# A change to a kernel

A Trainium2 kernel in Tile for eight cores. Each change is traced through the code before it is run; then its result is given, and at the end why.

## The inputs

From the reference program:

~~~python
kernel_name = 'mk_adaln_ffn_d1_seqx_r8_3f3190'
~~~

The reference program's inputs, by name, type and shape, before any split over the cores:

~~~text
x: bfloat16 [8, 256, 128]
cond_8: bfloat16 [8, 8]
L0_cond_skill_gate: bfloat16 [8, 128, 512]
L0_cond_skill_up: bfloat16 [8, 128, 512]
L0_cond_skill_down: bfloat16 [8, 512, 128]
L0_cond_shared_gate: bfloat16 [128, 512]
L0_cond_shared_up: bfloat16 [128, 512]
L0_cond_shared_down: bfloat16 [512, 128]
L0_ffn_shared_w1: bfloat16 [256, 128]
L0_ffn_shared_w2: bfloat16 [128, 256]
L0_ffn_expert_w1: bfloat16 [8, 256, 128]
L0_ffn_expert_w2: bfloat16 [8, 128, 256]
L0_ffn_router_w: bfloat16 [8, 128]
L0_ffn_ln_gamma: bfloat16 [128]
L0_ffn_ln_beta: bfloat16 [128]
~~~

## The kernel

This version passes the check below.

~~~python
from concourse import bass, mybir
from concourse.libnrt import ArmIdentity
from concourse.masks import make_identity
from concourse.kernels.custom_comms.operand import get_peer_info
BF = mybir.dt.bfloat16
F32 = mybir.dt.float32
U32 = mybir.dt.uint32
ACT = mybir.ActivationFunctionType
ALU = mybir.AluOpType
AX = mybir.AxisListType
ENG = mybir.EngineType
CORES = ("core_a", "core_b", "hbm")
def input_shard_spec():
    return {
        "x": (CORES, None, None),
        "cond_8": (CORES, None),
        "L0_ffn_expert_w1": (CORES, None, None),
        "L0_ffn_expert_w2": (CORES, None, None),
        "L0_ffn_shared_w1": (CORES, None),
        "L0_ffn_shared_w2": (CORES, None),
    }
def kernel(tc, ins, outs):
    nc = tc.nc
    ins = {k: v[:] for k, v in ins.items()}
    out = outs[0][:]
    PE, V, S, G, SP = nc.tensor, nc.vector, nc.scalar, nc.gpsimd, nc.sync
    skill = [ins["L0_cond_skill_" + n] for n in ("gate", "up", "down")]
    shared = [ins["L0_cond_shared_" + n] for n in ("gate", "up", "down")]
    arms = {}
    for k in range(128):
        a = ArmIdentity(k, n=128)
        arms[a.logical] = a
    with (
        tc.sbuf_pool(name="c", bufs=1) as cp,
        tc.sbuf_pool(name="w", bufs=4) as wp,
        tc.psum_pool(name="ps", bufs=2) as ps,
        tc.psum_pool(name="pa", bufs=1) as pa,
    ):
        wall = cp.tile([128, 8, 512], BF, name="wall")
        wall2 = cp.tile([128, 8, 64], BF, name="wall2")
        wloc = cp.tile([128, 512], BF, name="wloc")
        wloc2 = cp.tile([128, 64], BF, name="wloc2")
        osb = [cp.tile([128, 128], BF, name=f"osb{t}") for t in range(2)]
        gath = [cp.tile([32, 8, 4, 128], BF, name=f"gath{t}") for t in range(2)]
        own = cp.tile([32, 2, 4, 128], BF, name="own")
        lg = cp.tile([128, 8], BF, name="lg")
        x_sb = cp.tile([128, 256], BF, name="x_sb")
        raw = cp.tile([128, 768], BF, name="raw")
        mw = [[cp.tile([128, 512], BF, name=f"m{m}{n}") for n in "gud"] for m in range(3)]
        rw = cp.tile([128, 128], BF, name="rw")
        gam = cp.tile([128, 128], BF, name="gam")
        bet = cp.tile([128, 128], BF, name="bet")
        one = cp.tile([128, 128], BF, name="one")
        sm = cp.tile([128, 4], F32, name="sm")
        ident = cp.tile([128, 128], BF, name="ident")
        ident2 = cp.tile([128, 128], BF, name="ident2")
        iota = cp.tile([128, 8], U32, name="iota")
        mhalf = cp.tile([128, 1], F32, name="mhalf")
        warm = cp.tile([128, 1], F32, name="warm")
        qa = cp.tile([128, 768], BF, name="qa")
        qb = cp.tile([128, 768], BF, name="qb")
        wz = cp.tile([128, 512], BF, name="wz")
        cn = cp.tile([128, 4], F32, name="cn")
        sel = cp.tile([128, 6, 128], BF, name="sel")
        with tc.manual_schedule(engines={ENG.PE, ENG.DVE, ENG.Activation, ENG.Pool, ENG.SP}):
            make_identity(nc, ident[:])
            G.iota(iota[:], [[1, 8]], base=0, channel_multiplier=0)
            G.memset(mhalf[:], -0.5)
            G.dma_start(out=raw[0:32, 512:640], in_=ins["L0_ffn_shared_w1"])
            G.dma_start(out=raw[32:48, 512:768], in_=ins["L0_ffn_shared_w2"])
            SP.dma_start(out=lg[:], in_=ins["cond_8"].broadcast_to([128, 8]))
            SP.dma_start(out=x_sb[:], in_=ins["x"][0].rearrange("(p t) d -> p (t d)", t=2))
            SP.dma_start(out=raw[:, 0:256], in_=ins["L0_ffn_expert_w1"][0].rearrange("(p j) d -> p (j d)", j=2))
            SP.dma_start(out=mw[2][0][:], in_=shared[0])
            SP.dma_start(out=raw[:, 256:512], in_=ins["L0_ffn_expert_w2"][0])
            SP.dma_start(out=mw[2][1][:], in_=shared[1])
            V.memset(warm[:], 0.0)
            V.memset(wz[:].bitcast(U32), 0)
            V.memset(raw[0:32, 640:768], 0.0)
            V.memset(cn[:, 0:1], 0.5 / 256)
            V.memset(cn[:, 1:2], -0.5 / 256)
            V.memset(cn[0:32, 0:1], 0.5 / 128)
            V.memset(cn[0:32, 1:2], -0.5 / 128)
            V.memset(sm[:], 0.0)
            V.memset(one[:], 1.0)
            V.memset(sel[:].bitcast(U32), 0)
            V.memset(bet[:].bitcast(U32), 0)
            V.memset(rw[:].bitcast(U32), 0)
            V.memset(qa[:, 512:768].bitcast(U32), 0)
            V.memset(qb[:, 512:768].bitcast(U32), 0)
            cctx = tc.collective(
                replica_groups=[list(range(8))], shared_outs=[wall[:], wall2[:], gath[0][:], gath[1][:]], sems=4
            )
            with cctx as cc:
                s_w, s_w2, s_o = cc.sems[0], cc.sems[1], cc.sems[2:]
                S.activation(warm[:], warm[:], ACT.Gelu_apprx_tanh)
                mx = cp.tile([128, 8], BF, name="mx")
                ix = cp.tile([128, 8], U32, name="ix")
                df = cp.tile([128, 1], F32, name="df")
                th = cp.tile([128, 1], F32, name="th")
                wt = cp.tile([128, 2], F32, name="wt")
                V.max(out=mx[:], in_=lg[:])
                V.max_index(out=ix[:], in_max=mx[:], in_values=lg[:])
                V.tensor_tensor(out=df[:], in0=mx[:, 0:1], in1=mx[:, 1:2], op=ALU.subtract)
                def skill_src(n, v):
                    src = skill[n][bass.ds(v, 1)]
                    return (
                        src.rearrange("o h i -> (o h) i") if n < 2
                        else src.rearrange("o (p c) h -> (o p) (c h)", c=4)
                    )
                for e, eng in ((0, SP), (1, G)):
                    v = eng.value_load(ix[0:1, e : e + 1], min_val=0, max_val=7)
                    for n in range(3):
                        if e == 0 and n == 2:
                            SP.dma_start(out=rw[0:8, :], in_=ins["L0_ffn_router_w"])
                            SP.dma_start(out=bet[0:1, :], in_=ins["L0_ffn_ln_beta"].unsqueeze(0))
                            SP.dma_start(out=mw[2][2][:], in_=shared[2].rearrange("(p c) h -> p (c h)", c=4))
                        eng.dma_start(out=mw[e][n][:], in_=skill_src(n, v))
                SP.dma_start(out=gam[:], in_=ins["L0_ffn_ln_gamma"].unsqueeze(0).broadcast_to([128, 128]))
                wps = pa.tile([128, 512], F32, name="wps", tag="f")
                def spin(n, cols=512):
                    for _ in range(n):
                        PE.matmul(wps[:, :cols], lhsT=wz[:, 0:128], rhs=wz[:, :cols], start=True, stop=True)
                spin(5)
                xT = cp.tile([128, 256], BF, name="xT")
                ptx = pa.tile([128, 2, 128], BF, name="ptx", tag="pt")
                for t in range(2):
                    PE.transpose(ptx[:, t, :], x_sb[:, t * 128 : (t + 1) * 128], ident[:])
                hp = cp.tile([128, 4], F32, name="hp")
                hn = cp.tile([128, 4], F32, name="hn")
                junk = cp.tile([128, 256], BF, name="junk")
                def q_half(lo, hi, c):
                    V.tensor_scalar(hp[:, lo:hi], sm[:, lo:hi], c, 0.5e-5, ALU.mult, ALU.max)
                    V.tensor_scalar(hn[:, lo:hi], sm[:, lo:hi], -c, -0.5e-5, ALU.mult, ALU.min)
                def q_cmp(i, neg, W=V):
                    lo, hi = ((0, 128), (128, 256), (256, 512), (512, 768))[i]
                    P = 48 if i == 3 else 128
                    q, h, op = ((qa, hp, ALU.is_gt), (qb, hn, ALU.is_lt))[neg]
                    W.tensor_scalar(q[:P, lo:hi], raw[:P, lo:hi], h[:P, i : i + 1], h[:P, i : i + 1], op, ALU.mult)
                def q_mm(out_ap, sl, r0=0, r1=128):
                    for k, q in enumerate((qa, qb)):
                        PE.matmul(out_ap, lhsT=q[:, sl], rhs=ident2[:, r0:r1], start=(k == 0), stop=(k == 1))
                y = {}
                hids = {}
                gps, ups, gas, ubs = {}, {}, {}, {}
                def mm_g(m, t):
                    gps[m, t] = gp = ps.tile([128, 4, 128], F32, name="gp", tag="g")
                    for c in range(4):
                        PE.matmul(
                            gp[:, c, :], lhsT=mw[m][0][:, c:512:4], rhs=xT[:, t * 128 : (t + 1) * 128], start=True, stop=True
                        )
                def mm_u(m, t):
                    ups[m, t] = up = (ps if t or m == 2 else pa).tile(
                        [128, 4, 128], F32, name="up", tag="u" if t or m == 2 else ("y1", "f")[m]
                    )
                    for c in range(4):
                        PE.matmul(
                            up[:, c, :], lhsT=mw[m][1][:, c:512:4], rhs=xT[:, t * 128 : (t + 1) * 128], start=True, stop=True
                        )
                def gelu(m, t):
                    gas[m, t] = ga = wp.tile([128, 512], BF, name="ga", bufs=6)
                    S.activation(ga[:], gps[m, t][:].rearrange("p a b -> p (a b)"), ACT.Gelu_apprx_tanh)
                def ucopy(m, t):
                    ubs[m, t] = ub = wp.tile([128, 512], BF, name="ub", bufs=1)
                    S.activation(ub[:], ups[m, t][:].rearrange("p a b -> p (a b)"), ACT.Copy, scale=wt[:, m : m + 1])
                def mul(m, t, part=None):
                    if part in (None, 0):
                        hids[m, t] = wp.tile([128, 512], BF, name="hid", bufs=6)
                    c = slice(0, 512) if part is None else slice(part * 256, part * 256 + 256)
                    hv = hids[m, t][:, c]
                    u = ups[m, t][:].rearrange("p a b -> p (a b)")[:, c]
                    if (m, t) in ubs:
                        V.tensor_tensor(out=hv, in0=gas[m, t][:, c], in1=ubs[m, t][:, c], op=ALU.mult)
                    elif m == 2:
                        V.tensor_tensor(out=hv, in0=gas[m, t][:, c], in1=u, op=ALU.mult)
                    else:
                        V.scalar_tensor_tensor(hv, gas[m, t][:, c], wt[:, m : m + 1], u, ALU.mult, ALU.mult)
                def down(m, t, cs=(0, 1, 2, 3)):
                    if t not in y:
                        y[t] = pa.tile([128, 128], F32, name=f"y{t}", tag=f"y{t}")
                    for c in cs:
                        k = slice(c * 128, (c + 1) * 128)
                        PE.matmul(
                            y[t][:], lhsT=hids[m, t][:, k], rhs=mw[m][2][:, k],
                            start=(m == 2 and c == 0), stop=(m == 1 and c == 3),
                        )
                V.tensor_scalar(ident2[:], ident[:], 2.0, None, ALU.mult)
                V.tensor_reduce(
                    sm[:, 0:2], raw[:, 0:256].rearrange("p (j d) -> p j d", j=2), AX.X, ALU.add,
                    apply_absolute_value=True,
                )
                for t in range(2):
                    S.copy(
                        xT[:, t * 128 : (t + 1) * 128].rearrange("d (f e q) -> d e q f", f=2, e=2),
                        ptx[:, :, t * 64 : (t + 1) * 64].rearrange("d e (q f) -> d e q f", f=2),
                    )
                S.activation(junk[:48, :], raw[:48, 512:768], ACT.Abs, accum_out=sm[:48, 3:4])
                S.activation(junk[:], raw[:, 256:512], ACT.Abs, accum_out=sm[:, 2:3])
                S.activation(th[:], df[:], ACT.Tanh, scale=0.5)
                q_half(0, 2, 0.5 / 128)
                q_cmp(0, 0)
                q_cmp(0, 1)
                q_cmp(1, 0)
                q_cmp(1, 1)
                q_half(2, 3, 0.5 / 256)
                mm_g(2, 0)
                gelu(2, 0)
                mm_g(2, 1)
                gelu(2, 1)
                mm_u(2, 0)
                mm_u(2, 1)
                q_cmp(2, 1)
                q_cmp(2, 0)
                pq = pa.tile([128, 2, 128], F32, name="pq", tag="pt")
                hq = (hp, ALU.mult, 0.5e-5, ALU.max), (hn, ALU.mult, -0.5e-5, ALU.min)
                for k, (h, op0, lim, op1) in enumerate(hq):
                    G.tensor_scalar(h[:, 3:4], sm[:, 3:4], cn[:, k : k + 1], lim, op0, op1)
                q_cmp(3, 0, G)
                for j in range(2):
                    q_mm(pq[:, j, :], slice(j * 128, (j + 1) * 128))
                S.copy(wloc[:, 0:256], pq[:].rearrange("p a b -> p (a b)"))
                V.tensor_scalar(wt[:, 0:1], th[:], 0.5, 0.5, ALU.mult, ALU.add)
                mul(2, 0)
                mul(2, 1)
                V.tensor_scalar(wt[:, 1:2], th[:], -0.5, 0.5, ALU.mult, ALU.add)
                mm_g(0, 0)
                gelu(0, 0)
                pqb = pa.tile([128, 2, 128], F32, name="pqb", tag="y0")
                for j in range(2):
                    q_mm(pqb[:, j, :], slice(256 + j, 512, 2))
                mm_u(0, 0)
                S.copy(wloc[:, 256:512], pqb[:].rearrange("p a b -> p (a b)"))
                inc = cc.remote_dma_broadcast_einops(wall[:], wloc[:], remote_sem=s_w, repeat="R p f -> S p R f")
                q_cmp(3, 1, G)
                mm_g(1, 0)
                gelu(1, 0)
                mul(0, 0)
                mm_u(1, 0)
                mul(1, 0)
                mm_g(0, 1)
                gelu(0, 1)
                mm_u(0, 1)
                mul(0, 1)
                mm_g(1, 1)
                gelu(1, 1)
                mm_u(1, 1)
                rwp = pa.tile([128, 72], F32, name="rwp", tag="pt")
                PE.matmul(rwp[:, 64:72], lhsT=rw[:], rhs=ident[:, 0:8], start=True, stop=True)
                down(2, 0)
                down(0, 0)
                down(1, 0)
                rwT = cp.tile([128, 8], BF, name="rwT")
                S.copy(rwT[:], rwp[:, 64:72])
                ucopy(1, 1)
                q_mm(rwp[:, 0:48], slice(512, 640), 0, 48)
                q_mm(rwp[:, 48:64], slice(640, 768), 32, 48)
                down(2, 1)
                down(0, 1)
                st = cp.tile([128, 2, 6], F32, name="st")
                mv = cp.tile([128, 2, 2], F32, name="mv")
                ve = cp.tile([128, 2], F32, name="ve")
                rs = cp.tile([128, 2], F32, name="rs")
                cen = cp.tile([128, 2, 128], BF, name="cen")
                dg = cp.tile([128, 2, 128], BF, name="dg")
                hT = [cp.tile([128, 128], BF, name=f"hT{t}") for t in range(2)]
                gm = cp.tile([128, 2], F32, name="gm")
                oh = cp.tile([128, 2, 8], U32, name="oh")
                dgt = cp.tile([128, 2, 128], BF, name="dgt")
                def ln_stats(t):
                    V.bn_stats(st[:, t, :], y[t][:])
                    V.bn_aggr(mv[:, t, :], st[:, t, :])
                def ln_pow(t):
                    V.tensor_scalar(ve[:, t : t + 1], mv[:, t, 1:2], 1e-5, None, ALU.add)
                    G.tensor_tensor(out=rs[:, t : t + 1], in0=ve[:, t : t + 1], in1=mhalf[:], op=ALU.pow)
                def ln_cen(t):
                    V.scalar_tensor_tensor(cen[:, t, :], y[t][:], mv[:, t, 0:1], gam[:], ALU.subtract, ALU.mult)
                def ln_diag(t):
                    V.tensor_scalar(dg[:, t, :], ident[:], rs[:, t : t + 1], None, ALU.mult)
                pth = {}
                def ln_beta(t):
                    pth[t] = pa.tile([128, 128], F32, name=f"pth{t}", tag=("pt", "y1")[t])
                    PE.matmul(pth[t][:], lhsT=bet[:], rhs=one[:], start=True, stop=False)
                def ln_out(t):
                    p = pth[t]
                    PE.matmul(p[:], lhsT=cen[:, t, :], rhs=dg[:, t, :], start=False, stop=True)
                    (S.copy if t == 0 else V.tensor_copy)(hT[t][:], p[:])
                def router(t):
                    lp = pa.tile([128, 8], F32, name=f"lp{t}", tag="pt")[:]
                    m8, d8, t8, n8, e8 = (cp.tile([128, 8], F32, name=f"{n}{t}") for n in ("m8", "d8", "t8", "n8", "e8"))
                    i8 = cp.tile([128, 8], U32, name=f"i8{t}")
                    ss = cp.tile([128, 2], F32, name=f"ss{t}")
                    PE.matmul(lp, lhsT=hT[t][:], rhs=rwT[:], start=True, stop=True)
                    yield
                    V.max(out=m8[:], in_=lp)
                    yield
                    V.max_index(out=i8[:], in_max=m8[:], in_values=lp)
                    yield
                    V.tensor_tensor(out=d8[:], in0=lp, in1=m8[:, 0:1].broadcast_to([128, 8]), op=ALU.subtract)
                    S.activation(t8[:], d8[:], ACT.Tanh, scale=0.5)
                    yield
                    V.tensor_tensor(out=oh[:, t, :], in0=iota[:], in1=i8[:, 0:1].broadcast_to([128, 8]), op=ALU.is_equal)
                    yield
                    V.tensor_scalar(n8[:], t8[:], -1.0, 1.0, ALU.mult, ALU.add)
                    yield
                    V.reciprocal(n8[:], n8[:])
                    yield
                    V.scalar_tensor_tensor(e8[:], t8[:], 1.0, n8[:], ALU.add, ALU.mult, accum_out=ss[:, 0:1])
                    yield
                    V.reciprocal(gm[:, t : t + 1], ss[:, 0:1])
                    yield
                    G.tensor_scalar(dgt[:, t, :], ident[:], gm[:, t : t + 1], None, ALU.mult)
                    yield
                sv, ops = {}, {}
                zi = [0]
                def w1_of(e, j):
                    if e == 8:
                        return wsh[:, j * 128 : (j + 1) * 128]
                    return wall[:, e, j * 128 : (j + 1) * 128]
                def w2_of(e, j):
                    if e == 8:
                        return wall2[:, :, 32 + 16 * j : 48 + 16 * j]
                    return wall[:, e, 256 + j * 128 : 384 + j * 128]
                def zbank():
                    n = zi[0]
                    zi[0] += 1
                    return (pa if n % 3 == 2 else ps).tile([128, 2, 2, 128], F32, name="zp", tag=("g", "g", "y0")[n % 3])
                def ffn1(t, *es, split=False):
                    zp = zbank()
                    for k, e in enumerate(es):
                        for j in range(2):
                            PE.matmul(zp[:, k, j, :], lhsT=w1_of(e, j), rhs=hT[t][:], start=True, stop=True)
                    silu([(t, e) for e in es], zp, split)
                def shared1():
                    zp = zbank()
                    for t in range(2):
                        for j in range(2):
                            PE.matmul(zp[:, t, j, :], lhsT=w1_of(8, j), rhs=hT[t][:], start=True, stop=True)
                    silu([(0, 8), (1, 8)], zp)
                def silu(keys, zp, split=False):
                    s = wp.tile([128, 2, 2, 128], BF, name="s", bufs=10)
                    n = len(keys)
                    for c in [slice(k, k + 1) for k in range(n)] if split else [slice(0, n)]:
                        S.activation(s[:, c].rearrange("p a b c -> p (a b c)"), zp[:, c].rearrange("p a b c -> p (a b c)"), ACT.Silu)
                    for k, key in enumerate(keys):
                        sv[key] = s[:, k]
                fin = {}
                oi = [0]
                def fin_start(t):
                    fin[t] = pa.tile([128, 128], F32, name=f"fin{t}", tag=("f", "pt")[t])
                    PE.matmul(fin[t][:], lhsT=xT[:, t * 128 : (t + 1) * 128], rhs=ident[:], start=True, stop=False)
                def ffn2(t, *es):
                    n = oi[0]
                    oi[0] += 1
                    op = (pa if n % 3 == 2 else ps).tile([128, 2, 128], F32, name="op", tag=("u", "u", "y1")[n % 3])
                    for k, e in enumerate(es):
                        for j in range(2):
                            PE.matmul(op[:, k, :], lhsT=sv[t, e][:, j, :], rhs=w2_of(e, j), start=(j == 0), stop=(j == 1))
                    ops[t, es[0]] = op
                def pick(t, *es, at=0):
                    n = len(es)
                    V.copy_predicated(
                        sel[:, at : at + n], oh[:, t, es[0] : es[0] + n].unsqueeze(2).broadcast_to([128, n, 128]),
                        ops[t, es[0]][:, 0:n],
                    )
                def shared2(t):
                    for j in range(2):
                        PE.matmul(fin[t][:], lhsT=sv[t, 8][:, j, :], rhs=w2_of(8, j), start=False, stop=False)
                def finish(t):
                    acc = (4, 5, 2, 3) if t else (0, 1)
                    for k in acc:
                        PE.matmul(fin[t][:], lhsT=dgt[:, t, :], rhs=sel[:, k, :], start=False, stop=k == acc[-1])
                    S.copy(osb[t][:], fin[t][:])
                S.copy(wloc2[:], rwp[:, 0:64])
                S.activation(warm[:], warm[:], ACT.Silu)
                ln_beta(0)
                ln_stats(0)
                ln_pow(0)
                inc2 = cc.remote_dma_broadcast_einops(wall2[:], wloc2[:], remote_sem=s_w2, repeat="R p f -> S p R f")
                ln_cen(0)
                mul(1, 1)
                wps = ps.tile([128, 512], F32, name="wps2", tag="g")
                spin(2)
                down(1, 1)
                ln_diag(0)
                ln_out(0)
                ln_stats(1)
                ln_pow(1)
                cc.wait_inc(s_w, inc, acquire=[wall[:]])
                r0, r1 = router(0), router(1)
                def step(r, n=1):
                    for _ in range(n):
                        next(r)
                step(r0)
                ffn1(0, 0)
                step(r0)
                ln_cen(1)
                ffn1(0, 1, 2)
                step(r0, 3)
                ln_diag(1)
                ffn1(0, 3, 4)
                step(r0)
                ffn1(0, 5, 6)
                ln_beta(1)
                ln_out(1)
                step(r0)
                ffn2(0, 0)
                fin_start(0)
                pick(0, 0)
                step(r0)
                ffn1(0, 7)
                ffn2(0, 1, 2)
                step(r1, 2)
                pick(0, 1, 2)
                cc.wait_inc(s_w2, inc2, acquire=[wall2[:]])
                wsh = cp.tile([128, 256], BF, name="wsh")
                G.tensor_copy(wsh[:].rearrange("p (r i) -> p r i", r=8), wall2[:, :, 0:32])
                ffn1(1, 0, 1)
                step(r1, 2)
                step(r0)
                ffn2(0, 3, 4)
                pick(0, 3, 4)
                step(r0)
                ffn1(1, 2, 3)
                step(r1, 2)
                ffn2(0, 5, 6)
                pick(0, 5, 6)
                step(r1)
                shared1()
                ffn2(0, 7)
                pick(0, 7, at=1)
                step(r1)
                ffn1(1, 4, 5)
                ffn2(1, 0, 1)
                pick(1, 0, 1, at=2)
                step(r1, 2)
                ffn1(1, 6, 7, split=True)
                shared2(0)
                ffn2(1, 2, 3)
                finish(0)
                pick(1, 2, 3, at=2)
                fin_start(1)
                ffn2(1, 4, 5)
                pick(1, 4, 5, at=4)
                shared2(1)
                ffn2(1, 6)
                pick(1, 6, at=2)
                ffn2(1, 7)
                pick(1, 7, at=3)
                finish(1)
                for arm in tc.SwitchCoreId([ENG.Pool, ENG.SP, ENG.DVE, ENG.Activation]):
                    me = arm.logical % 8
                    root = arms[arm.logical - me]
                    peer = get_peer_info(arm.pa, root.pa)
                    mask = peer.peer_dma_mask
                    for t in range(2):
                        if me:
                            cc.remote_dma_fused([
                                bass.RemoteDMATransfer(
                                    pieces=[
                                        (
                                            [bass.Src(osb[t][b * 32 : b * 32 + 32, :])],
                                            [bass.Dst(
                                                gath[t][:, me, b, :], rid=peer.peer_routing_id, pnc=peer.peer_pid,
                                                write_sem=s_o[t].sem,
                                            )],
                                        )
                                        for b in range(4)
                                    ],
                                    dma_engine_mask=mask, alu_op=0,
                                )
                            ])
                        else:
                            dst = out.rearrange("r (t q b) d -> t q r (b d)", t=2, b=4)[t]
                            src = gath[t][:].rearrange("q r b d -> q r (b d)")
                            for b in range(4):
                                V.tensor_copy(own[:, t, b, :], osb[t][b * 32 : b * 32 + 32, :])
                            if t:
                                S.dma_start(
                                    out=out[0].rearrange("(t q b) d -> q t (b d)", t=2, b=4),
                                    in_=own[:].rearrange("q t b d -> q t (b d)"),
                                )
                            cc.wait_inc(s_o[t], 3 * 16 + 4 * 8, acquire=[gath[t][:]])
                            SP.dma_start(out=dst[:, 1:], in_=src[:, 1:])
~~~

## The check

Each version is built for the chip and then run in the instruction-level simulator with its race detector on. The run must end, and the outputs must be finite and agree with the reference within bounds. A version can fail by a data race, a semaphore race, a deadlock, NaN or inf, wrong values, a read of memory that it has not written, or a refusal by the build. The simulator fills memory that was never written with NaN and refuses most reads of bytes that still belong to an earlier tile. Tile gives a tile its slot at its first write; tiles of one tag take their slots in the order in which the code first writes them, while other ready work may be reordered; a deadlock over slots is found when the kernel is built. The race detector takes semaphore waits and drains, with what follows from them, as order. Queue order serves between TensorE's matmuls and transposes, except in the row-tile case below; on another engine it does not order a compute instruction's write after an earlier compute instruction's read, whatever the distance. It also counts as data races, when nothing orders them, two engines on one PSUM bank and 32-partition quadrant, reads included; two matmuls from different row tiles of one tiling mode into one bank and quadrant; and two Pool instructions in which different Q7 cores both read or both write the same 16 partitions, the cores being counted from each operand's start partition. A wait on an engine's compute instruction covers its earlier compute instructions. Most reads of SBUF or PSUM bytes last written under another tensor's name are refused, padding included.

## Change 1, to the kernel above

~~~diff
--- before.py
+++ after.py
@@ -189,6 +189,9 @@
                     sm[:, 0:2], raw[:, 0:256].rearrange("p (j d) -> p j d", j=2), AX.X, ALU.add,
                     apply_absolute_value=True,
                 )
+                S.activation(th[:], df[:], ACT.Tanh, scale=0.5)
+                S.activation(wt[:, 0:1], th[:], ACT.Copy, bias=0.5, scale=0.5)
+                S.activation(wt[:, 1:2], th[:], ACT.Copy, bias=0.5, scale=-0.5)
                 for t in range(2):
                     S.copy(
                         xT[:, t * 128 : (t + 1) * 128].rearrange("d (f e q) -> d e q f", f=2, e=2),
@@ -196,7 +199,6 @@
                     )
                 S.activation(junk[:48, :], raw[:48, 512:768], ACT.Abs, accum_out=sm[:48, 3:4])
                 S.activation(junk[:], raw[:, 256:512], ACT.Abs, accum_out=sm[:, 2:3])
-                S.activation(th[:], df[:], ACT.Tanh, scale=0.5)
                 q_half(0, 2, 0.5 / 128)
                 q_cmp(0, 0)
                 q_cmp(0, 1)
@@ -219,10 +221,7 @@
                 for j in range(2):
                     q_mm(pq[:, j, :], slice(j * 128, (j + 1) * 128))
                 S.copy(wloc[:, 0:256], pq[:].rearrange("p a b -> p (a b)"))
-                V.tensor_scalar(wt[:, 0:1], th[:], 0.5, 0.5, ALU.mult, ALU.add)
                 mul(2, 0)
-                mul(2, 1)
-                V.tensor_scalar(wt[:, 1:2], th[:], -0.5, 0.5, ALU.mult, ALU.add)
                 mm_g(0, 0)
                 gelu(0, 0)
                 pqb = pa.tile([128, 2, 128], F32, name="pqb", tag="y0")
@@ -234,19 +233,20 @@
                 q_cmp(3, 1, G)
                 mm_g(1, 0)
                 gelu(1, 0)
+                mul(2, 1)
                 mul(0, 0)
+                mm_g(0, 1)
+                gelu(0, 1)
                 mm_u(1, 0)
                 mul(1, 0)
-                mm_g(0, 1)
-                gelu(0, 1)
                 mm_u(0, 1)
                 mul(0, 1)
+                down(2, 0)
                 mm_g(1, 1)
                 gelu(1, 1)
                 mm_u(1, 1)
                 rwp = pa.tile([128, 72], F32, name="rwp", tag="pt")
                 PE.matmul(rwp[:, 64:72], lhsT=rw[:], rhs=ident[:, 0:8], start=True, stop=True)
-                down(2, 0)
                 down(0, 0)
                 down(1, 0)
                 rwT = cp.tile([128, 8], BF, name="rwT")
@@ -324,30 +324,19 @@
                     n = zi[0]
                     zi[0] += 1
                     return (pa if n % 3 == 2 else ps).tile([128, 2, 2, 128], F32, name="zp", tag=("g", "g", "y0")[n % 3])
-                def ffn1(t, *es, split=False):
+                def ffn1(t, *es):
                     zp = zbank()
                     for k, e in enumerate(es):
                         for j in range(2):
                             PE.matmul(zp[:, k, j, :], lhsT=w1_of(e, j), rhs=hT[t][:], start=True, stop=True)
-                    silu([(t, e) for e in es], zp, split)
-                def shared1():
-                    zp = zbank()
-                    for t in range(2):
-                        for j in range(2):
-                            PE.matmul(zp[:, t, j, :], lhsT=w1_of(8, j), rhs=hT[t][:], start=True, stop=True)
-                    silu([(0, 8), (1, 8)], zp)
-                def silu(keys, zp, split=False):
+                    silu([(t, e) for e in es], zp)
+                def silu(keys, zp):
                     s = wp.tile([128, 2, 2, 128], BF, name="s", bufs=10)
-                    n = len(keys)
-                    for c in [slice(k, k + 1) for k in range(n)] if split else [slice(0, n)]:
-                        S.activation(s[:, c].rearrange("p a b c -> p (a b c)"), zp[:, c].rearrange("p a b c -> p (a b c)"), ACT.Silu)
+                    c = slice(0, len(keys))
+                    S.activation(s[:, c].rearrange("p a b c -> p (a b c)"), zp[:, c].rearrange("p a b c -> p (a b c)"), ACT.Silu)
                     for k, key in enumerate(keys):
                         sv[key] = s[:, k]
-                fin = {}
                 oi = [0]
-                def fin_start(t):
-                    fin[t] = pa.tile([128, 128], F32, name=f"fin{t}", tag=("f", "pt")[t])
-                    PE.matmul(fin[t][:], lhsT=xT[:, t * 128 : (t + 1) * 128], rhs=ident[:], start=True, stop=False)
                 def ffn2(t, *es):
                     n = oi[0]
                     oi[0] += 1
@@ -366,10 +355,14 @@
                     for j in range(2):
                         PE.matmul(fin[t][:], lhsT=sv[t, 8][:, j, :], rhs=w2_of(8, j), start=False, stop=False)
                 def finish(t):
-                    acc = (4, 5, 2, 3) if t else (0, 1)
+                    acc = (2, 3, 4, 5) if t else (0, 1)
                     for k in acc:
                         PE.matmul(fin[t][:], lhsT=dgt[:, t, :], rhs=sel[:, k, :], start=False, stop=k == acc[-1])
                     S.copy(osb[t][:], fin[t][:])
+                fin = {}
+                def fin_start(t):
+                    fin[t] = pa.tile([128, 128], F32, name=f"fin{t}", tag=("f", "pt")[t])
+                    PE.matmul(fin[t][:], lhsT=xT[:, t * 128 : (t + 1) * 128], rhs=ident[:], start=True, stop=False)
                 S.copy(wloc2[:], rwp[:, 0:64])
                 S.activation(warm[:], warm[:], ACT.Silu)
                 ln_beta(0)
@@ -379,6 +372,7 @@
                 ln_cen(0)
                 mul(1, 1)
                 wps = ps.tile([128, 512], F32, name="wps2", tag="g")
+                fin_start(0)
                 spin(2)
                 down(1, 1)
                 ln_diag(0)
@@ -404,48 +398,46 @@
                 ln_out(1)
                 step(r0)
                 ffn2(0, 0)
-                fin_start(0)
                 pick(0, 0)
                 step(r0)
-                ffn1(0, 7)
+                cc.wait_inc(s_w2, inc2, acquire=[wall2[:]])
+                wsh = cp.tile([128, 256], BF, name="wsh")
+                G.tensor_copy(wsh[:].rearrange("p (r i) -> p r i", r=8), wall2[:, :, 0:32])
+                ffn1(0, 7, 8)
                 ffn2(0, 1, 2)
                 step(r1, 2)
                 pick(0, 1, 2)
-                cc.wait_inc(s_w2, inc2, acquire=[wall2[:]])
-                wsh = cp.tile([128, 256], BF, name="wsh")
-                G.tensor_copy(wsh[:].rearrange("p (r i) -> p r i", r=8), wall2[:, :, 0:32])
                 ffn1(1, 0, 1)
                 step(r1, 2)
                 step(r0)
                 ffn2(0, 3, 4)
+                ffn1(1, 2, 3)
                 pick(0, 3, 4)
                 step(r0)
-                ffn1(1, 2, 3)
-                step(r1, 2)
+                step(r1)
+                ffn1(1, 4, 5)
                 ffn2(0, 5, 6)
                 pick(0, 5, 6)
                 step(r1)
-                shared1()
                 ffn2(0, 7)
                 pick(0, 7, at=1)
                 step(r1)
-                ffn1(1, 4, 5)
+                ffn1(1, 6, 7)
                 ffn2(1, 0, 1)
                 pick(1, 0, 1, at=2)
-                step(r1, 2)
-                ffn1(1, 6, 7, split=True)
+                step(r1)
+                ffn1(1, 8)
                 shared2(0)
                 ffn2(1, 2, 3)
+                pick(1, 2, 3, at=4)
+                step(r1)
+                ffn2(1, 4, 5)
+                pick(1, 4, 5, at=2)
                 finish(0)
-                pick(1, 2, 3, at=2)
                 fin_start(1)
-                ffn2(1, 4, 5)
-                pick(1, 4, 5, at=4)
+                ffn2(1, 6, 7)
+                pick(1, 6, 7, at=4)
                 shared2(1)
-                ffn2(1, 6)
-                pick(1, 6, at=2)
-                ffn2(1, 7)
-                pick(1, 7, at=3)
                 finish(1)
                 for arm in tc.SwitchCoreId([ENG.Pool, ENG.SP, ENG.DVE, ENG.Activation]):
                     me = arm.logical % 8
~~~

### Trace

1. The diff, in order.
   - Tanh on `th` moves up. `wt[:, 0:1]` and `wt[:, 1:2]` are now written by ScalarE `Copy` with scale and bias, and the two VectorE writes go.
   - `mul(2, 1)` moves below `gelu(1, 0)`.
   - `mm_g(0, 1)`/`gelu(0, 1)` move above `mm_u(1, 0)`.
   - `down(2, 0)` moves above `mm_g(1, 1)` (tags g, f, u, y0).
   - `split` and `shared1` go; expert 8 is now an `ffn1` operand (tags g, g, y0; pool tag `s`).
   - `finish` reorders `acc`; `fin_start` is redefined lower.
   - `fin_start(0)` is called before `spin(2)` (tag f).
   - The tail changes: `wall2` wait and `wsh` copy earlier, `ffn1(0, 7, 8)`, `ffn1(1, 8)`, new `step(r1)` places, new `sel` indices, `ffn2(1, 6, 7)`.

2. New ScalarE operands. `S.activation(wt[:, 0:1], th[:], ACT.Copy, bias=0.5, scale=0.5)` computes 0.5·th+0.5, and the second gives 0.5−0.5·th. These are the same numbers as the removed VectorE lines. The Trainium skill's ScalarE page gives func(scale·in+bias) with immediates allowed. `df` is written by `V.tensor_tensor(out=df[:]...` well above, and Tile orders the read of `th` after the tanh. First users of `wt` are `mul(0, 0)` and `ucopy(1, 1)`, both later.

3. Can the moved muls starve a slot? Tag u in `ps` has two slots: up(2,0), up(2,1), up(0,1), up(1,1).
   - up(0,1) needs up(2,0) freed by `mul(2, 0)`, which is earlier in the text.
   - up(1,1) needs `mul(2, 1)`, which now stands before `mul(0, 0)` and so before `mm_u(1, 1)`.
   - Tag g is gp(2,0), gp(2,1), gp(0,0), gp(1,0), gp(0,1), gp(1,1), each taking a slot whose gelu stands two tiles earlier.
   - `ga` and `hid` have six tiles for six buffers.

   No wait points forwards in the manual order.

4. `down(2, 0)` earlier: y[0] takes tag y0 after `pqb`, whose only reader is `S.copy(wloc[:, 256:512], ...)`, above. `hids[2, 0]` comes from `mul(2, 0)`, above. The group starts at m=2, c=0 and stops at m=1, c=3; nothing else enters that bank between.

5. `fin_start(0)` early: tag f, one slot. Its users are wps, up(1,0), fin0. up(1,0) is last read by `mul(1, 0)`, above. `xT` and `ident` are written long before. The following `spin(2)` writes `wps2` under tag g, a different bank, so the open group in fin0 keeps its bits.

6. Do the zbank trips still close? n=0 (0,0) g; 1 (0,1,2) g; 2 (0,3,4) y0; 3 (0,5,6) g; 4 (0,7,8) g; 5 (1,0,1) y0; 6 (1,2,3) g; 7 (1,4,5) g; 8 (1,6,7) y0; 9 (1,8) g. That is ten `s` tiles for `bufs=10`. Each earlier silu precedes the reuse. The n=2 use of y0 follows `ln_cen(0)`, the last reader of y[0].

7. `ffn2` trips: (0,0) u, (0,1,2) u, (0,3,4) y1, (0,5,6) u, (0,7) u, (1,0,1) y1, (1,2,3) u, (1,4,5) u, (1,6,7) y1.
   - The third follows pth1's reader in `ln_out(1)`.
   - The sixth needs `pick(0, 3, 4)`, above.
   - The seventh needs `pick(0, 5, 6)`, the eighth `pick(0, 7, at=1)`.
   - The ninth needs `pick(1, 0, 1, at=2)`.

   All stand earlier.

8. `wall2` wait earlier: `inc2` is returned by the broadcast well before, and every core issues it before waiting. `wsh` is written by `G.tensor_copy` before `ffn1(0, 7, 8)` reads it. Both operands are in SBUF, so Pool may do it. `sv[0, 8]` and `sv[1, 8]` exist before their `shared2`.

9. `sel` indices: token half 1 uses experts 0,1→2,3; 2,3→4,5; 4,5→2,3; 6,7→4,5. Each one-hot row predicates into exactly one place, and `acc=(2, 3, 4, 5)` sums all four over zeroed memory. `finish(0)` reads only 0 and 1. The selection is sound.

10. Generators are advanced by hand, so does each router still run out? Segments of `router`, each ended by a yield: 1 matmul, 2 max, 3 max_index, 4 d8 and tanh, 5 oh, 6 n8, 7 reciprocal, 8 e8, 9 gm, 10 `G.tensor_scalar(dgt[:, t, :], ...)`. Ten calls are needed.
    - r0 after the change: 1+1+3+1+1+1+1+1 = 10. `dgt[:, 0, :]` is written after `pick(0, 3, 4)`.
    - r1 before the change: 2+2+2+1+1+2 = 10.

11. r1 after the change: `step(r1, 2)` after `ffn2(0, 1, 2)` gives 2; `step(r1, 2)` after `ffn1(1, 0, 1)` gives 4; `step(r1)` before `ffn1(1, 4, 5)` gives 5; after `pick(0, 5, 6)` 6; after `pick(0, 7, at=1)` 7; after `pick(1, 0, 1, at=2)` 8; after `pick(1, 2, 3, at=4)` 9. No further `step(r1)` follows, and nothing else calls `next`. Segment 9 writes `gm[:, 1:2]`; segment 10 is never traced.

12. Who else writes `dgt[:, 1, :]`? The tile is declared as `dgt = cp.tile([128, 2, 128], BF, name="dgt")` with no memset, and its only writer is the router's last segment. `finish(1)` still executes `PE.matmul(fin[t][:], lhsT=dgt[:, t, :], rhs=sel[:, k, :], ...)` with t=1, four times. Those 256 bytes per partition are unwritten, in a pool of `bufs=1` under a tag of their own. The simulator holds NaN there, so if the read itself is not stopped, fin1, `osb[1]` and half the output become NaN.

13. Remaining orders for r1: `oh[:, 1]` is written at segment 5, before `pick(1, 0, 1, at=2)`. lp1 is last read at segment 4, before `fin_start(1)` takes tag pt. These close.

14. Weighing: slots, banks, indices and waits close. The missing tenth step of r1 is certain on every schedule and on every core. The forecast is a failure at `finish(1)`, as a read of never-written memory in `dgt[:, 1, :]`; the close alternative is the same fault reported by its NaN.

Verdict before the run: it reads memory that it has not written, or goes out of bounds (chance of passing: 3 in 100).

### Result

The version read memory that it had not written, or went out of bounds.

~~~text
concourse.bass_interp.WorkerFailure: Worker process crashed during simulation: 1 (exit code 1), 2 (exit code 1), 3 (exit code 1), 4 (exit code 1), 5 (exit code 1), 6 (exit code 1), 7 (exit code 1), 8 (exit code 1)
Worker 1 raised RuntimeError: Attempt to read data for sbuf tensor dgt_385 (id: 74) accessed memory that's uninitialized
(The other workers' errors are in this exception's `raised`, and on stderr.)
~~~

## Trying a fix

Steps 11 and 12 found it. The refused `dgt_385` is tile `dgt`: `r1` gets nine of ten calls, so its last segment, the only writer of `dgt[:, 1, :]`, is never traced and `finish(1)` reads that half. One more step after `pick(1, 2, 3, at=4)` supplies it.

~~~diff
--- before.py
+++ after.py
@@ -431,5 +431,5 @@
                 ffn2(1, 2, 3)
                 pick(1, 2, 3, at=4)
-                step(r1)
+                step(r1, 2)
                 ffn2(1, 4, 5)
                 pick(1, 4, 5, at=2)
~~~

`r1` now gets 2+2+1+1+1+1+2 = 10 calls, so `gm[:, 1:2]` and then `dgt[:, 1, :]` are written before `finish(1)`. The tenth segment yields, so `next` does not run out. The added Pool instruction takes no PSUM slot and reads only `ident` and `gm`. The tag orders, the ten `s` tiles and the `sel` indices close on recount. What remains is a race or wrong value that the crash hid. Chance of passing: 90 in 100.

The patched version passed the check.

The run confirms that the tenth call cures the fault: the traced program now holds the write of `dgt[:, 1, :]` before `finish(1)`, and the forecast's sum of ten is right. It gives up no part of the change and forces no further order than the write itself needs. `r0` already had ten calls, so it needs no mending. The patched version was not run on a chip.

## Why change 1 failed

The rule comes from the code: `router` is a Python generator, so a segment becomes part of the kernel only when `next` reaches it. In the passing kernel the calls on `r1`, 2+2+2+1+1+2 = 10, ended before `finish(1)`.

A chip would be harmed as well: with that instruction absent from the program, the four matmuls would weight the second token half by whatever SBUF held (not run).

The trace in hindsight. Step 11 decided it, with step 12 finding no other writer. The recount agrees: ten segments, ten calls for `r0`, nine for `r1`, four reads in `finish(1)`, 256 bytes per partition.

One detail of step 2 is incomplete: it names `mul(0, 0)` and `ucopy(1, 1)` as the first users of `wt`, but `mul(1, 0)` reads `wt[:, 1:2]` before `ucopy(1, 1)` does. It too stands after the new ScalarE writes, so the conclusion holds.

The result settles the doubt left in step 12: the read itself is refused, before a NaN reaches an output. The pass of the patched version shows that the slot, bank, `sel` index and `wall2` doubts of steps 3 to 9 hide no failure of this check.

To carry over. When a change redistributes hand-written `next` calls over a generator that emits instructions, count the calls per generator against its yields, and check that the segment writing each later operand is reached before its read.
